# A change to a kernel

A Trainium2 kernel in raw Bass. Each change is traced through the code before it is run; then its result is given, and at the end why.

## The inputs

From the reference program:

~~~python
kernel_name = 'mk_seq_postln_d1_jaxref_r4_1a34f2'
~~~

The reference program's inputs, by name, type and shape:

~~~text
L0_attn_x: float32 [4, 1024, 256]
L0_attn_Wq: float32 [256, 256]
L0_attn_Wk: float32 [256, 256]
L0_attn_Wv: float32 [256, 256]
L0_attn_Wo: float32 [256, 256]
L0_ffn_ln_w: float32 [256]
L0_ffn_ln_b: float32 [256]
L0_ffn_router_w: float32 [256, 8]
L0_ffn_gate_w: float32 [8, 256, 512]
L0_ffn_up_w: float32 [8, 256, 512]
L0_ffn_down_w: float32 [8, 512, 256]
L0_ffn_sh_gate: float32 [256, 512]
L0_ffn_sh_up: float32 [256, 512]
L0_ffn_sh_down: float32 [512, 256]
~~~

## The kernel

This version passes the check below. Parts that the changes do not touch are left out, as marked.

~~~python
from contextlib import ExitStack
import itertools
import concourse.bass as bass
# ... lines 4 to 9 stand in the diff
ACT = mybir.ActivationFunctionType
X = mybir.AxisListType.X
P = 128
BATCH, SEQ, D = 4, 1024, 256
HEADS = 16
DK = D // HEADS
TOKENS = BATCH * SEQ
DC = D // P
BLOCK = 512
BT = BLOCK // P
BLOCKS = TOKENS // BLOCK
TILES = TOKENS // P
SEQ_TILES = SEQ // P
GROUP = 4
GROUPS = HEADS // GROUP
UNITS = BATCH * GROUPS
GD = GROUP * DK
# ... lines 27 to 37 stand in the diff
REGION = TOKENS + P
HALF = P // 2
SPLITS = 5
FULLS = 31
LISTED = FULLS + SPLITS - 1
# ... lines 43 to 45 left out
SQUARE = 32
def wait(eng, semaphore, value):
    if not isinstance(value, int) or value > 0:
        eng.wait_ge(semaphore, value)
def stand(eng, marker):
    eng.sem_inc(marker, 1)
# ... lines 52 to 54 left out
    def sb(self, name, shape, dtype=F32):
        return self.ctx.enter_context(self.nc.sbuf_tensor(name, shape, dtype))
    def ps(self, name, shape, dtype=F32):
        return self.ctx.enter_context(self.nc.psum_tensor(name, shape, dtype))
    def sem(self, name):
        return self.ctx.enter_context(self.nc.semaphore(name))
class Unit:
    RING = 3
    def __init__(self, i, slot, turn):
        self.i, self.slot, self.turn = i, slot, turn
    def ahead(self, k):
        return Unit(self.i + k, (self.slot + k) % self.RING, self.turn + (self.slot + k) // self.RING)
    def exists(self):
        return not isinstance(self.i, int) or self.i < UNITS
    @staticmethod
    def number(i):
        return Unit(i, i % Unit.RING, i // Unit.RING)
def each_unit(step):
    for i in range(UNITS):
        step(Unit.number(i))
OWN_STEPS = 8
# ... lines 76 to 87 stand in the diff
        work += [width[s], 2 * width[s], width[s - 1]]
    until = [round(len(pieces) * d / sum(work)) for d in itertools.accumulate(work)]
    early = len(pieces) - until[3 * OWN_STEPS - 1]
    places = []
    for begin, end in zip([0] + until, until):
        places.append([(k + early) % len(pieces) for k in range(begin, end)])
    return steps, pieces, places, early
def bank_plan(pieces, places, early):
    users = [("piece", 0, n) for n in range(len(pieces))]
    users += [("piece", 1, n) for n in range(2)] + [("max", 0, 0)] + [("piece", 1, n) for n in range(2, early)]
    for u in range(UNITS):
        for s in range(len(places) // 3):
            of = u + (1 if s < OWN_STEPS else 2)
            for slot in range(3 * s, 3 * s + 3):
                if slot == 28 and u + 1 < UNITS:
                    users.append(("max", u + 1, 0))
                users += [("piece", of, n) for n in places[slot] if of < UNITS]
    free = users.index(("piece", UNITS - 1, len(pieces) - 1)) + 1
    bank = {user: at % Maxima.BANKS if at < free else Maxima.BANKS - 1 for at, user in enumerate(users)}
    last, previous = {}, {}
    for user in users:
        previous[user] = last.get(bank[user])
        last[bank[user]] = user
    return bank, previous
class Maxima:
    BANKS = 3
    def __init__(self, nc, early, b, scratch, ident):
        self.nc, self.scratch, self.ident = nc, scratch, ident
        ring = Unit.RING
# ... lines 117 to 137 stand in the diff
        self.normed = b.sem("normed")
        self.pool_stood, self.dve_stood = b.sem("pool_stood_a"), b.sem("dve_stood_a")
        self.max_ps = None
    def bank(self, kind, u, n):
# ... lines 142 to 160 stand in the diff
            return
        kind, u, n = user
        if kind == "piece":
            pe.wait_ge(self.piece_reduced, self.PIECES * u + n + 1)
        elif kind == "max":
            pe.wait_ge(self.neg_copied, u + 1)
        else:
            pe.wait_ge(self.normed, 2 * u + n + 1)
    def find_max(self, pe, u, which):
        if not u.exists():
# ... lines 171 to 189 stand in the diff
            return
        pe.wait_ge(self.combined, u.i + 1)
        self.bank_free(pe, "max", u.i, 0)
        self.nc.tensor.transpose(self.bank("max", u.i, 0)[:GROUP * SEQ_TILES, :P],
                                 self.maxima[:, u.slot, 0].rearrange("p h t -> p (h t)"),
                                 self.ident[:]).then_inc(self.max_turned, 1)
    def negate(self, act, u):
# ... lines 197 to 203 stand in the diff
        if not u.exists():
# ... lines 205 to 261 stand in the diff
    PAIRS = 2 * BLOCKS
    RING = 4
    LATE = 8
    until = [(k + 1) * (PAIRS - LATE) // PAIRS for k in range(PAIRS - 1)] + [PAIRS]
    values_after = [range(begin, end) for begin, end in zip([0] + until, until)]
    stacks_until = [min(max(0, 2 * (k - 2)), 2 * m.STACK_DMAS) for k in range(PAIRS)]
    stacks_after = [range(begin, end) for begin, end in zip([0] + stacks_until, stacks_until)]
    with ExitStack() as ctx:
        b = Bufs(nc, ctx)
        w_qk = b.sb("w_qk", [P, 2, DC, D])
        w_v = b.sb("w_v", [P, DC, D])
        tables = b.sb("tables", [P, 2, 4, BLOCK])
# ... lines 274 to 281 stand in the diff
        warm = b.sb("warm", [P, P])
        warm_made = b.sem("warm_made")
# ... lines 284 to 287 left out
        tables_in = b.sem("tables_in")
        x_loaded = [b.sem(f"x_loaded{i}") for i in range(BLOCKS)]
# ... lines 290 to 297 stand in the diff
        block = ctx.enter_context(nc.Block(no_gpsimd_drain=True))
        @block.sync
        def _(sp):
            def load_x(i):
                sp.dma_start(x_t[:, i], x_cols[:, :, i * BLOCK:(i + 1) * BLOCK]).then_inc(x_loaded[i], 16)
            def store(k):
                i, which = k // 2, k % 2
                batch, odd = i // 2, i % 2
                sp.wait_ge(low_ready, k + 1)
                for g in range(GROUPS):
                    dst = scratch["qk"][which][batch * GROUPS + g].rearrange("n (e r) t -> n e r t", e=2)
                    sp.dma_start(dst[:, :, :, odd * BLOCK:(odd + 1) * BLOCK].rearrange("n e r t -> r n e t"),
                                 parts[g * 32:(g + 1) * 32, k % RING]).then_inc(stored[k % RING], 16)
            def load_tables(which):
                now = slice(2 * which, 2 * which + 2)
                sp.dma_start(tables[:, 0, now], io["tables"][:, 0, now]).then_inc(first_tables_in[which], 16)
# ... lines 314 to 320 left out
            load_x(1)
            sp.dma_start(tables[:, 1], io["tables"][:, 1]).then_inc(tables_in, 16)
# ... lines 323 to 328 stand in the diff
                    for r in range(RING):
                        sp.wait_ge(stored[r], 16 * GROUPS)
                for n in stacks_after[k]:
                    m.load(sp, second if n >= m.STACK_DMAS else first, [n % m.STACK_DMAS])
            m.load(sp, second, range(stacks_until[-1] - m.STACK_DMAS, m.STACK_DMAS))
            m.send_neg(sp, first)
            sp.wait_ge(wo_in, 16)
            for r in range(RING):
                sp.wait_ge(stored[r], 16 * GROUPS * PAIRS // RING)
        @block.tensor
        def _(pe):
            def pair(k):
                i, which = k // 2, k % 2
# ... lines 342 to 350 left out
            def half_values(k, t):
                i, half = k // 2, k % 2
                wait(pe, v_kept, k - 1)
                for c in range(DC):
                    at = (2 * half + t) * P
# ... lines 356 to 365 left out
            for k in range(PAIRS):
# ... lines 367 to 370 left out
                pair(k)
                if k == PAIRS - 1:
# ... lines 373 to 375 left out
                        pe.wait_ge(wv_in, 16)
                    values(n)
# ... lines 378 to 384 stand in the diff
            until = [(k + 1) * m.PIECES // (len(halves) + 1) for k in range(len(halves))]
            for begin, end, (n, t) in zip([0] + until, until, halves):
                m.find_max(pe, first, range(begin, end))
                half_values(n, t)
            m.find_max(pe, first, range(until[-1], m.PIECES))
            m.find_max(pe, second, range(2))
            m.turn_max(pe, first)
            halves = [(n, t) for n in late[-2:] for t in range(2)]
            until = [2 + (k + 1) * (m.EARLY - 2) // (len(halves) + 1) for k in range(len(halves))]
            for begin, end, (n, t) in zip([2] + until, until, halves):
                m.find_max(pe, second, range(begin, end))
                half_values(n, t)
            m.find_max(pe, second, range(until[-1], m.EARLY))
        @block.scalar
        def _(act):
# ... lines 400 to 409 stand in the diff
                act.wait_ge(v_done, k + 1)
                dst = v_all[:, batch * GROUPS:(batch + 1) * GROUPS, odd * BT + 2 * half:odd * BT + 2 * half + 2]
                nc.scalar.copy(dst.rearrange("p g t e -> p t g e"),
                               v_ps[:, k % 2].rearrange("p t (g e) -> p t g e", g=GROUPS)).then_inc(v_kept, 1)
            for k in range(PAIRS):
                high(k)
                for n in values_after[k] if k < PAIRS - 1 else ():
                    keep_v(n)
# ... lines 418 to 424 stand in the diff
            for n in values_after[PAIRS - 1][-2:]:
                keep_v(n)
        @block.vector
        def _(dve):
            def turn(k):
                i, which = k // 2, k % 2
                dve.wait_ge(qk_done, k + 1)
                wide = [P, 2, BLOCK]
                cos = tables[:, i % 2, 2 * which].unsqueeze(1).to_broadcast(wide)
                sin = tables[:, i % 2, 2 * which + 1].unsqueeze(1).to_broadcast(wide)
                nc.vector.tensor_tensor(cosed[:, k % 2], qk_ps[:, k % 2], cos, ALU.mult)
                wait(dve, rot_ready, k)
# ... lines 437 to 444 stand in the diff
            nc.vector.memset(warm[:], 0.0).then_inc(warm_made, 1)
            for k in range(PAIRS):
# ... lines 447 to 452 left out
            dve.wait_ge(m.wide_made, 1)
            m.reduce(dve, first, range(m.PIECES))
            m.combine(dve, first)
            m.reduce(dve, second, range(m.EARLY - 2))
        @block.gpsimd
        def _(pool):
            nc.gpsimd.memset(keep["ident"][:], 0.0).then_inc(ident_half, 1)
            pool.wait_ge(ident_half, 1)
            nc.gpsimd.affine_select(out=keep["ident"][:], in_=keep["ident"][:], compare_op=ALU.not_equal, fill=1.0,
                                    base=0, pattern=[[-1, P]], channel_multiplier=1).then_inc(ident_made, 1)
            pool.wait_ge(ident_made, 1)
# ... lines 464 to 482 stand in the diff
    dim = np.arange(0, DK, 2, dtype=np.float32)
    inv_freq = (np.float32(1.0) / np.power(np.float32(THETA), dim / np.float32(DK))).astype(np.float32)
    angle = np.arange(SEQ, dtype=np.float32)[None, :] * inv_freq[:, None]
    pair = np.arange(P) // GROUP % (DK // 2)
    cos, sin = np.cos(angle)[pair], np.sin(angle)[pair]
    scale = np.float32(DK ** -0.5)
    both = np.stack([cos * scale, sin * scale, cos, sin], axis=1).astype(np.float32)
    return np.ascontiguousarray(both.reshape(P, 4, 2, BLOCK).transpose(0, 2, 1, 3))
def rope_order():
    return [(g * GROUP + h) * DK + 2 * j + e
            for e in range(2) for g in range(GROUPS) for j in range(DK // 2) for h in range(GROUP)]
class Front:
# ... lines 495 to 498 left out
    def __init__(self, nc, io, keep, scratch, b):
        self.nc, self.io, self.scratch, self.ident, self.wo_t = nc, io, scratch, keep["ident"], keep["wo_t"]
# ... lines 501 to 509 left out
        self.heads = b.sb("heads_in", [P, 2, DC, BLOCK])
# ... lines 511 to 521 left out
        self.row = b.sb("row", [P, 2, BT, D])
# ... lines 523 to 533 left out
        self.first = b.sb("first", [P, BT])
# ... lines 535 to 541 left out
        self.before = b.sb("before", [P, P], BF16)
# ... lines 543 to 567 left out
        self.dve_stood, self.pool_stood = b.sem("dve_stood"), b.sem("pool_stood")
# ... lines 569 to 576 left out
    def normalise(self, dve, u, c):
# ... lines 578 to 582 left out
        wait(dve, self.heads_stored[c], 16 * GROUP * u.i)
        rows = self.out_t[:].rearrange("p (b e) -> p b e", e=SQUARE)
        nc.vector.reciprocal(self.recip[:, c], rows[:, :, DK]).then_inc(self.recip_done, 1)
# ... lines 586 to 589 left out
    def store_heads(self, sp, u, c):
# ... lines 591 to 593 left out
        rows = self.scratch["heads"][u.i, c].rearrange("(b i) (h d) -> h i b d", i=SQUARE, h=GROUP)
        for h in range(GROUP):
            sp.dma_start(rows[h], self.heads_out[SQUARE * h:SQUARE * (h + 1), c]).then_inc(self.heads_stored[c], 16)
    def load(self, sp, i, batch, odd):
# ... lines 598 to 600 left out
        for g in range(GROUPS):
            for half in range(GD // SQUARE):
                c, a = divmod(g * GD + half * SQUARE, P)
                sp.dma_start(self.heads[a:a + SQUARE, odd, c].rearrange("i (b j) -> i b j", j=SQUARE),
                             self.scratch["heads"][batch * GROUPS + g, odd].rearrange(
                                 "(b i) (k j) -> k i b j", i=SQUARE, j=SQUARE)[half]).then_inc(self.heads_in[odd], 16)
    def times_wo(self, pe, i, batch, odd, tiles=range(BT)):
# ... lines 608 to 645 left out
    def turn_heads(self, dve, i, batch, odd):
        dve.wait_ge(self.heads_in[odd], 16 * GROUPS * GD // SQUARE * (batch + 1))
        wait(dve, self.wo_done, i)
        self.nc.vector.transpose(self.heads_t[:].rearrange("p c n -> p (c n)"),
                                 self.heads[:, odd].rearrange("p c n -> p (c n)")).then_inc(self.heads_turned, 1)
    def keep_xf(self, act, copy, i, batch, odd):
        act.wait_ge(self.xf_turned, i + 1)
        wait(act, self.up_done, BT * (i - 1))
        copy(self.xf_t[:, odd], self.front_ps[:]).then_inc(self.xf_t_kept, 1)
# ... lines 655 to 763 left out
    def make_consts(self, pool):
# ... lines 765 to 768 left out
        nc.gpsimd.iota(self.number_i[:], pattern=[[0, BT], [1, EXPERTS]], base=0,
                       channel_multiplier=0).then_inc(self.const_step, 1)
        nc.gpsimd.iota(self.token_i[:], pattern=[[P, BT]], base=0, channel_multiplier=1).then_inc(self.const_step, 1)
        nc.gpsimd.iota(self.tail_token_i[:], pattern=[[0, 1]], base=TOKENS, channel_multiplier=1).then_inc(self.const_step, 1)
        nc.gpsimd.iota(self.region_i[:], pattern=[[REGION, EXPERTS]], base=0, channel_multiplier=0).then_inc(self.const_step, 1)
        nc.gpsimd.iota(self.slot_i[:], pattern=[[1, LISTED]], base=0, channel_multiplier=0).then_inc(self.const_step, 1)
        nc.gpsimd.memset(self.ones_e[:], 1.0).then_inc(self.const_step, 1)
        nc.gpsimd.memset(self.tail_row[:], 0.0).then_inc(self.const_step, 1)
        nc.gpsimd.memset(self.row[:], 0.0).then_inc(self.const_step, 1)
# ... lines 778 to 781 left out
        nc.gpsimd.affine_select(out=self.before[:], in_=self.before[:], compare_op=ALU.is_gt, fill=0.0, base=0,
                                pattern=[[1, P]], channel_multiplier=-1).then_inc(self.const_step, 1)
        pool.wait_ge(self.const_step, self.CONSTS)
    def fill_tails(self, sp):
        sp.wait_ge(self.const_step, self.CONSTS)
        for e in range(EXPERTS):
            first = slice(e * REGION, e * REGION + P)
            sp.dma_start(self.scratch["rows"][first], self.tail_row[:, :D]).then_inc(self.row_tails_set, 16)
            sp.dma_start(self.scratch["sums"][first], self.tail_row[:]).then_inc(self.sum_tails_set, 16)
# ... lines 791 to 809 left out
def attend(nc, io, keep, scratch):
    ident, v_all, m, f = keep["ident"], keep["v_all"], keep["maxima"], keep["front"]
# ... lines 812 to 814 left out
    RING = Unit.RING
    steps, places = m.steps, m.places
    STEPS = len(steps)
    DIAGONAL = [s for s, (c, mt, _) in enumerate(steps) if mt >= BT * c]
    k_stack, q_stack, normed = m.k_stack, m.q_stack, m.normed
    with ExitStack() as ctx:
        b = Bufs(nc, ctx)
        probs = b.sb("probs", [P, RING, GROUP, BLOCK])
        v_ones = b.sb("v_ones", [P, RING, SEQ_TILES, GROUP, 2 * DK])
        scores_ps = b.ps("scores_ps", [P, 2, 2, BLOCK])
# ... lines 825 to 828 left out
        pool_stood = m.pool_stood
# ... lines 830 to 832 left out
        def _(sp):
# ... lines 834 to 838 left out
            def step(u):
# ... lines 840 to 846 left out
                if u.i in (GROUPS + 4, GROUPS + 6):
                    for c in range(2):
                        sp.wait_ge(heads_stored[c], 16 * GROUP * GROUPS)
# ... lines 850 to 857 left out
        @block.tensor
        def _(pe):
# ... lines 860 to 872 stand in the diff
                if isinstance(u.i, int) and u.i < 0:
                    return
                c, mt, n0 = steps[s]
                if s == 0:
                    pe.wait_ge(v_grouped, u.i + 1)
                if mt == 0:
# ... lines 879 to 883 left out
                last_of_chunk = s + 1 == STEPS or steps[s + 1][0] != c
                for h in range(GROUP):
                    last = nc.tensor.matmul(out_ps[32 * h:32 * h + 32, n0:], v_ones[:, u.slot, mt, h],
                                            probs[:, s % RING, h, n0:], start=(mt == 0), stop=last_of_chunk)
                last.then_inc(pv_done, 1)
            def step(u):
                for s in range(STEPS):
                    behind = u if s else u.ahead(-1)
                    ahead = u.ahead(1) if s < OWN_STEPS else u.ahead(2)
                    if (u.i, s) == OPEN["times_wo"]:
                        pe.wait_ge(m.piece_reduced, m.PIECES * UNITS)
# ... lines 895 to 905 left out
                        f.times_wo(pe, 0, 0, 0, range(BT // 2))
                    if (u.i, s) == (OPEN["times_wo"][0], OPEN["times_wo"][1] + 1):
# ... lines 908 to 914 stand in the diff
        @block.scalar
        def _(act):
# ... lines 917 to 925 stand in the diff
                    return
                act.wait_ge(pv_done, STEPS * u.i + (BT if c == 0 else STEPS))
                wait(act, out_turned, 2 * u.i + c)
                nc.scalar.copy(f.out_sb[:], out_ps[:]).then_inc(out_copied, 1)
# ... lines 930 to 939 left out
            copy_out(Unit.number(UNITS - 1), 1)
# ... lines 941 to 974 left out
        def _(pool):
            for r in range(RING):
                nc.gpsimd.memset(v_ones[:, r], 1.0).then_inc(v_filled, 1)
            def group_v(u):
# ... lines 979 to 981 left out
                pool.wait_ge(v_filled, min(u.i + 1, RING))
                stand(pool, pool_stood)
                nc.gpsimd.tensor_copy(v_ones[:, u.slot, :, :, :DK],
                                      v_all[:, u.i].rearrange("p t (h d) -> p t h d", h=GROUP)).then_inc(v_grouped, 1)
            def drop_later_keys(u, s):
                c, mt, n0 = steps[s]
                pool.wait_ge(exp_done, 2 * (STEPS * u.i + s) + 2)
                stand(pool, pool_stood)
                tile = probs[:, s % RING, :, n0:n0 + P]
                nc.gpsimd.affine_select(out=tile, in_=tile, compare_op=ALU.is_ge, fill=0.0, base=0,
                                        pattern=[[0, GROUP], [1, P]], channel_multiplier=-1).then_inc(masked, 1)
            def step(u):
                for s in range(STEPS):
                    if s in DIAGONAL:
                        drop_later_keys(u, s)
                    if s == 8:
                        group_v(u.ahead(1))
# ... lines 999 to 1005 stand in the diff
                    if (u.i, s) == OPEN["scale"]:
                        f.make_rstd(pool, 0, 1)
            group_v(Unit.number(0))
# ... lines 1009 to 1014 left out
def feed(nc, io, keep, scratch, out):
    ident, wo_t, gate_w, up_w, down_w = keep["ident"], keep["wo_t"], keep["gate"], keep["up"], keep["down"]
    f = keep["front"]
    ROW_RING, SUM_RING = 4, 3
# ... lines 1019 to 1023 left out
    dve_stood, pool_stood = f.dve_stood, f.pool_stood
    xf_made, xf_t_kept, placed = f.xf_made, f.xf_t_kept, f.placed
    row_made, token_used = f.row_made, f.token_used
    rows_scattered, sums_scattered, row = f.rows_scattered, f.sums_scattered, f.row
    with ExitStack() as ctx:
# ... lines 1029 to 1038 left out
        tiles = b.sb("tiles", [P, EXPERTS])
        ends = b.sb("ends", [P, EXPERTS])
        starts = b.sb("starts", [P, EXPERTS])
        slot = b.sb("slot", [P, LISTED])
        begun = b.sb("begun", [P, LISTED, EXPERTS])
        owner = b.sb("owner", [P, LISTED])
        base = b.sb("base", [P, LISTED])
# ... lines 1046 to 1050 left out
        half = b.sb("half", [P, 2 * SPLITS])
# ... lines 1052 to 1057 left out
        rows = b.sb("rows_in", [P, ROW_RING, D])
# ... lines 1059 to 1092 left out
        def block_down(i, t):
            second = t == 1 or (t == BT - 1 and isinstance(i, int) and i == BLOCKS - 1)
# ... lines 1095 to 1115 left out
        def _(sp):
            sp.dma_start(sh_down[:], io["sh_down"].rearrange("(c p) n -> p c n", p=P)).then_inc(down_in, 16)
            sp.wait_ge(f.heads_stored[0], 16 * GROUP * (UNITS - 1))
            sp.wait_ge(f.heads_stored[1], 16 * GROUP * (UNITS - 1))
            def step(batch):
# ... lines 1121 to 1124 left out
                if isinstance(batch, int) and batch == 0:
                    f.store_heads(sp, Unit.number(UNITS - 1), 1)
                    sp.wait_ge(f.heads_stored[0], 16 * GROUP * UNITS)
                    sp.wait_ge(f.heads_stored[1], 16 * GROUP * UNITS)
# ... lines 1129 to 1151 left out
            def load_sums(j):
# ... lines 1153 to 1157 left out
                if is_split(j):
                    for h in range(2):
                        k = 2 * (j - SPLIT_FROM) + h
                        start = sp.value_load(half_source_i[0:1, k:k + 1], min_val=0, max_val=EXPERTS * REGION - P)
                        sp.dma_start(sums[h * HALF:(h + 1) * HALF, j % SUM_RING],
                                     scratch["sums"][bass.ds(start, HALF)]).then_inc(sums_in[j % SUM_RING], 16)
# ... lines 1164 to 1166 left out
                sp.dma_start(sums[:, j % SUM_RING], scratch["sums"][bass.ds(start, P)]).then_inc(
# ... lines 1168 to 1183 left out
        def _(pe):
# ... lines 1185 to 1262 left out
            def expert_down(j):
                if j != 1:
                    pe.wait_ge(added, TILES + max(j - 1, 0))
                if is_split(j):
# ... lines 1267 to 1269 left out
                    for c in range(IC):
                        for q in range(P // SQUARE):
                            at = c * P + q * SQUARE
# ... lines 1273 to 1328 left out
        def _(act):
# ... lines 1330 to 1333 left out
            def copy_gate(j):
# ... lines 1335 to 1337 left out
                if is_split(j):
                    act.wait_ge(halves_made, 1)
                    for h in range(2):
# ... lines 1341 to 1343 left out
                        nc.scalar.copy(gate_now[:, h], gate_w[:, e]).then_inc(gate_copied, 1)
# ... lines 1345 to 1348 left out
                nc.scalar.copy(gate_now[:, w % 2], gate_w[:, e]).then_inc(gate_copied, 1)
            def keep_split(j):
# ... lines 1351 to 1353 left out
                nc.scalar.copy(silu[:, j % 2], front_ps[:, 0]).then_inc(split_kept, 1)
            def copy_down(j):
# ... lines 1356 to 1363 left out
                nc.scalar.copy(down_now[:, 0], down_w[:, e]).then_inc(down_copied[0], 1)
# ... lines 1365 to 1406 left out
        def _(dve):
# ... lines 1408 to 1425 left out
            def turn_rows(j):
# ... lines 1427 to 1431 left out
                nc.vector.transpose(rows_t[:, j % 2], rows[:, j % ROW_RING]).then_inc(rows_turned, 1)
# ... lines 1433 to 1452 left out
            def make_tables():
# ... lines 1454 to 1477 left out
                nc.vector.tensor_copy(source_i[:], base[:]).then_inc(sources_made, 1)
# ... lines 1479 to 1592 left out
            def normalise(j):
                dve.wait_ge(slot_rstd_made, j + 1)
                dve.wait_ge(slot_moments_made, j + 1)
                nc.vector.tensor_scalar(final[:, j % 2], final[:, j % 2], slot_moments[:, j % 2, 0:1],
                                        slot_rstd[:, j % 2:j % 2 + 1], ALU.subtract, ALU.mult).then_inc(final_made, 1)
# ... lines 1598 to 1615 left out
        def _(pool):
            def scatter_rows(i, odd):
# ... lines 1618 to 1620 left out
                for t in range(BT):
                    nc.gpsimd.indirect_dma_start(
                        scratch["rows"], bass.IndirectOffsetOnAxis(place_i[:, odd, t:t + 1], 0),
                        row[:, odd, t], None).then_inc(rows_scattered[odd], 16)
# ... lines 1625 to 1672 left out
            scatter_out(SLOTS - 1)
            pool.wait_ge(out_stored[0], 16 * ((SLOTS + 1) // 2))
# ... lines 1675 to 1681 stand in the diff
    }
    with ExitStack() as ctx:
        b = Bufs(nc, ctx)
        keep = {
            "ident": b.sb("ident", [P, P]),
# ... lines 1687 to 1690 left out
        with ExitStack() as early_ctx:
            early = Bufs(nc, early_ctx)
            keep["maxima"] = Maxima(nc, early, b, scratch, keep["ident"])
            keep["qk_ps"] = early.ps("qk_ps", [P, 2, 2, BLOCK])
# ... lines 1695 to 1697 left out
        keep["v_all"] = shared[:].rearrange("p (u t e) -> p u t e", u=UNITS, t=SEQ_TILES)
        keep["down"] = shared[:].rearrange("p (e c d) -> p e c d", e=EXPERTS, c=IC)
        with ExitStack() as banks_ctx:
            keep["maxima"].max_ps = Bufs(nc, banks_ctx).ps("max_ps", [P, Maxima.BANKS, BLOCK])
# ... lines 1702 to 1731 left out
~~~

## The check

Each version is built for the chip and then run in the instruction-level simulator with its race detector on. The run must end, and the outputs must be finite and agree with the reference within bounds. A version can fail by a data race, a semaphore race, a deadlock, NaN or inf, wrong values, a read of memory that it has not written, or a refusal by the build. The simulator fills memory that was never written with NaN and refuses most reads of bytes that still belong to an earlier tile.

## Change 1, to the kernel above

~~~diff
--- before.py
+++ after.py
@@ -4,6 +4,7 @@
 from concourse import mybir
 import numpy as np
 F32 = mybir.dt.float32
+F32R = mybir.dt.float32r
 BF16 = mybir.dt.bfloat16
 I32 = mybir.dt.int32
 ALU = mybir.AluOpType
@@ -27,11 +28,14 @@
 THETA = 10000.0
 EPS = 1e-5
 NEG = -3.0e38
-PARTS = 3
-K_PART = [0, 0, 1, 1, 0, 2]
-Q_PART = [0, 1, 0, 1, 2, 0]
+PARTS = 2
+K_PART = [0, 0, 1]
+Q_PART = [0, 1, 0]
 ROWS = DK * len(K_PART)
 ROWS_MAX = ROWS + PARTS
+SIDES = 2
+SIDE = P // SIDES
+PER_SIDE = GROUP // SIDES
 EXPERTS = 8
 INNER = 512
 IC = INNER // P
@@ -76,12 +80,15 @@
 def attend_plan():
     order = [[0, 3, 2, 1], [0, 4, 5, 6, 7, 1, 2, 3]]
     steps = [(c, mt, max(mt - BT * c, 0) * P) for c in range(2) for mt in order[c]]
-    pieces = []
+    by_side = [PER_SIDE * side + k for k in range(PER_SIDE) for side in range(SIDES)]
+    pieces = [(PER_SIDE * side, PER_SIDE, [(0, 0), (BT, 1)], P) for side in range(SIDES)]
     for t in range(SEQ_TILES):
         for chunk in range(t // BT + 1):
             keys = min((t + 1) * P - chunk * BLOCK, BLOCK)
-            heads = {P: 4, 2 * P: 2}.get(keys, 1)
-            pieces += [(h, heads, t, chunk, keys) for h in range(0, GROUP, heads)]
+            if keys == 2 * P:
+                pieces += [(PER_SIDE * side, PER_SIDE, [(t, chunk)], keys) for side in range(SIDES)]
+            elif keys > 2 * P:
+                pieces += [(h, 1, [(t, chunk)], keys) for h in by_side]
     width = [BLOCK - n0 for _, _, n0 in steps]
     work = []
     for s in range(len(steps)):
@@ -117,21 +124,20 @@
         self.steps, self.pieces, self.places, self.EARLY = attend_plan()
         self.PIECES = len(self.pieces)
         self.bank_at, self.previous = bank_plan(self.pieces, self.places, self.EARLY)
-        self.STACK_DMAS = 2 * len(K_PART)
-        self.k_stack = early.sb("k_stack", [P, ring, GROUP, SEQ], BF16)
-        self.q_stack = early.sb("q_stack", [P, ring, GROUP, SEQ], BF16)
+        self.STACK_DMAS = 2 * len(K_PART) * SIDES
+        self.k_stack = early.sb("k_stack", [P, ring, PER_SIDE, SEQ])
+        self.q_stack = early.sb("q_stack", [P, ring, PER_SIDE, SEQ])
         self.maxima = early.sb("maxima", [P, ring, 2, GROUP, SEQ_TILES])
         self.neg_max = early.sb("neg_max", [GROUP * SEQ_TILES, P])
-        self.neg_rest = early.sb("neg_rest", [GROUP * SEQ_TILES, P])
-        self.neg_parts = early.sb("neg_parts", [GROUP * SEQ_TILES, PARTS, P], BF16)
-        self.ident_bf = early.sb("ident_bf", [P, P], BF16)
-        self.mask = early.sb("mask", [P, P], BF16)
+        self.neg_parts = early.sb("neg_parts", [GROUP * SEQ_TILES, PARTS, P])
+        self.ident_bf = early.sb("ident_bf", [P, SIDES, P], BF16)
+        self.mask = early.sb("mask", [P, SIDES, P], BF16)
         self.mask_wide = early.sb("mask_wide", [P, BLOCK])
         self.masked_out = early.sb("masked_out", [P, 6, BLOCK], BF16)
         self.loaded = [b.sem(f"stacks_loaded{r}") for r in range(ring)]
         self.neg_loaded = b.sem("neg_loaded")
         self.consts_half, self.consts_made = b.sem("consts_half"), b.sem("consts_made")
-        self.k_ones, self.wide_made = b.sem("k_ones"), b.sem("wide_made")
+        self.ones_made, self.k_ones, self.wide_made = b.sem("ones_made"), b.sem("k_ones"), b.sem("wide_made")
         self.piece_done, self.piece_reduced = b.sem("piece_done"), b.sem("piece_reduced")
         self.combined, self.max_turned = b.sem("combined"), b.sem("max_turned")
         self.neg_copied, self.neg_split = b.sem("neg_copied"), b.sem("neg_split")
@@ -142,19 +148,32 @@
         return self.max_ps[:, self.bank_at[kind, u, n]]
     def load(self, sp, u, which):
         for n in which:
+            which, rest = divmod(n, len(K_PART) * SIDES)
+            e, side = divmod(rest, SIDES)
             stack, part, src = ((self.k_stack, K_PART, self.scratch["qk"][1]),
-                                (self.q_stack, Q_PART, self.scratch["qk"][0]))[n // len(K_PART)]
-            e = n % len(K_PART)
-            sp.dma_start(stack[e * DK:(e + 1) * DK, u.slot].rearrange("d h t -> d (h t)"),
-                         src[u.i, part[e]].rearrange("(d h) t -> d (h t)", h=GROUP)).then_inc(self.loaded[u.slot], 16)
+                                (self.q_stack, Q_PART, self.scratch["qk"][0]))[which]
+            row = side * SIDE + e * DK
+            sp.dma_start(stack[row:row + DK, u.slot].rearrange("d h t -> d (h t)"),
+                         src[u.i, part[e]].rearrange("(d s h) t -> s d (h t)", s=SIDES, h=PER_SIDE)[side]).then_inc(
+                             self.loaded[u.slot], 16)
+    def load_ones(self, sp):
+        sp.wait_ge(self.ones_made, 1)
+        for side in range(SIDES):
+            for n in range(PARTS):
+                row = side * SIDE + ROWS + n
+                runs = Unit.RING * PER_SIDE * SEQ // (PARTS * P)
+                sp.dma_start(self.k_stack[row:row + 1].rearrange("o r h (a c) -> o (r h a) c", c=PARTS * P),
+                             self.neg_parts[:runs].rearrange("p n c -> p (n c)")).then_inc(self.k_ones, 16)
     def send_neg(self, sp, u):
         if not u.exists():
             return
-        for n, steps in enumerate((1, 3, 4)):
-            sp.wait_ge(self.neg_split, 4 * u.i + steps)
-            dst = self.q_stack[ROWS + n:ROWS + n + 1, u.slot]
-            sp.dma_start(dst.rearrange("o h (t c) -> o (h t) c", c=P),
-                         self.neg_parts[:, n]).then_inc(self.neg_loaded, 16)
+        rows = PER_SIDE * SEQ_TILES
+        for n in range(PARTS):
+            sp.wait_ge(self.neg_split, PARTS * u.i + n + 1)
+            for side in range(SIDES):
+                row = side * SIDE + ROWS + n
+                sp.dma_start(self.q_stack[row:row + 1, u.slot].rearrange("o h (t c) -> o (h t) c", c=P),
+                             self.neg_parts[side * rows:(side + 1) * rows, n]).then_inc(self.neg_loaded, 16)
     def bank_free(self, pe, kind, u, n):
         user = self.previous[kind, u, n]
         if user is None:
@@ -171,19 +190,30 @@
             return
         nc = self.nc
         for n in which:
-            h0, heads, t, chunk, keys = self.pieces[n]
+            h0, heads, tiles, keys = self.pieces[n]
             if n == 0:
                 pe.wait_ge(self.loaded[u.slot], 16 * self.STACK_DMAS * (u.turn + 1))
             self.bank_free(pe, "piece", u.i, n)
-            for k in range(heads):
-                part = self.bank("piece", u.i, n)[:, k * keys:(k + 1) * keys]
-                diagonal = chunk == t // BT and heads > 1
-                last = nc.tensor.matmul(part, self.q_stack[:ROWS, u.slot, h0 + k, t * P:(t + 1) * P],
-                                        self.k_stack[:ROWS, u.slot, h0 + k, chunk * BLOCK:chunk * BLOCK + keys],
-                                        start=True, stop=not diagonal)
-                if diagonal:
-                    last = nc.tensor.matmul(part[:, keys - P:], self.ident_bf[:], self.mask[:],
-                                            start=False, stop=True)
+            bank = self.bank("piece", u.i, n)
+            side, first = divmod(h0, PER_SIDE)
+            rows = slice(side * SIDE, side * SIDE + ROWS)
+            for a, (t, chunk) in enumerate(tiles):
+                for k in range(heads):
+                    at = (a * heads + k) * keys
+                    last = nc.tensor.matmul(
+                        bank[:, at:at + keys],
+                        self.q_stack[rows, u.slot, first + k, t * P:(t + 1) * P].bitcast(F32R),
+                        self.k_stack[rows, u.slot, first + k, chunk * BLOCK:chunk * BLOCK + keys].bitcast(F32R),
+                        start=(at == 0), stop=heads == 1)
+            if heads > 1:
+                parts = len(tiles) * heads
+                each = bank[:, :parts * keys].rearrange("p (a k) -> p a k", a=parts)
+                rows = slice(side * SIDE, (side + 1) * SIDE)
+                for half in range(SIDES):
+                    skip = half * SIDE
+                    mask = self.mask[rows, half ^ side, skip:].unsqueeze(1).to_broadcast([SIDE, parts, P - skip])
+                    last = nc.tensor.matmul(each[:, :, keys - P + skip:], self.ident_bf[rows, half ^ side], mask,
+                                            start=False, stop=half == SIDES - 1)
             last.then_inc(self.piece_done, 1)
     def turn_max(self, pe, u):
         if not u.exists():
@@ -197,7 +227,7 @@
         if not u.exists():
             return
         act.wait_ge(self.max_turned, u.i + 1)
-        wait(act, self.neg_split, 4 * u.i)
+        wait(act, self.neg_split, PARTS * u.i)
         self.nc.scalar.mul(self.neg_max[:], self.bank("max", u.i, 0)[:GROUP * SEQ_TILES, :P],
                            -1.0).then_inc(self.neg_copied, 1)
     def reduce(self, dve, u, which):
@@ -205,57 +235,63 @@
             return
         nc = self.nc
         for n in which:
-            h0, heads, t, chunk, keys = self.pieces[n]
+            h0, heads, tiles, keys = self.pieces[n]
             if n == 0:
                 wait(dve, self.max_turned, u.i - 2)
             dve.wait_ge(self.piece_done, self.PIECES * u.i + n + 1)
+            bank = self.bank("piece", u.i, n)
+            t, chunk = tiles[0]
             if chunk == t // BT and heads == 1:
                 wait(dve, self.piece_reduced, self.PIECES * u.i + n - 3)
                 stand(dve, self.dve_stood)
                 nc.vector.tensor_tensor_reduce(
-                    self.masked_out[:, n % 6, :keys], self.bank("piece", u.i, n)[:, :keys],
+                    self.masked_out[:, n % 6, :keys], bank[:, :keys],
                     self.mask_wide[:, BLOCK - keys:], 1.0, NEG, ALU.add, ALU.max,
-                    self.maxima[:, u.slot, chunk, h0:h0 + 1, t]).then_inc(self.piece_reduced, 1)
+                    self.maxima[:, u.slot, chunk, h0:h0 + 1, t - chunk * BT]).then_inc(self.piece_reduced, 1)
                 continue
-            nc.vector.tensor_reduce(self.maxima[:, u.slot, chunk, h0:h0 + heads, t],
-                                    self.bank("piece", u.i, n)[:, :heads * keys].rearrange("p (h k) -> p h k", h=heads),
+            chunks = slice(chunk, chunk + len(tiles))
+            nc.vector.tensor_reduce(self.maxima[:, u.slot, chunks, h0:h0 + heads, t - chunk * BT],
+                                    bank[:, :len(tiles) * heads * keys].rearrange("p (a h k) -> p a h k", a=len(tiles), h=heads),
                                     X, ALU.max).then_inc(self.piece_reduced, 1)
     def combine(self, dve, u):
         if not u.exists():
             return
         dve.wait_ge(self.piece_reduced, self.PIECES * (u.i + 1))
-        both = self.maxima[:, u.slot, :, :, BT:]
-        self.nc.vector.tensor_tensor(both[:, 0], both[:, 0], both[:, 1], ALU.max).then_inc(self.combined, 1)
+        first, second = self.maxima[:, u.slot, 0, :, BT:], self.maxima[:, u.slot, 1, :, :BT]
+        self.nc.vector.tensor_tensor(first, first, second, ALU.max).then_inc(self.combined, 1)
     def split_neg(self, pool, u):
         if not u.exists():
             return
-        nc, n = self.nc, 4 * u.i
-        neg_max, neg_rest, neg_parts = self.neg_max, self.neg_rest, self.neg_parts
+        nc, n = self.nc, PARTS * u.i
+        neg_max, neg_parts = self.neg_max, self.neg_parts
         pool.wait_ge(self.neg_copied, u.i + 1)
-        wait(pool, self.neg_loaded, 16 * PARTS * u.i)
+        wait(pool, self.neg_loaded, 16 * PARTS * SIDES * u.i)
         stand(pool, self.pool_stood)
-        nc.gpsimd.tensor_copy(neg_parts[:, 0], neg_max[:]).then_inc(self.neg_split, 1)
+        nc.gpsimd.tensor_copy(neg_parts[:, 0].bitcast(F32R), neg_max[:]).then_inc(self.neg_split, 1)
         pool.wait_ge(self.neg_split, n + 1)
-        nc.gpsimd.tensor_tensor(neg_rest[:], neg_max[:], neg_parts[:, 0], ALU.subtract).then_inc(self.neg_split, 1)
-        pool.wait_ge(self.neg_split, n + 2)
-        stand(pool, self.pool_stood)
-        nc.gpsimd.tensor_copy(neg_parts[:, 1], neg_rest[:]).then_inc(self.neg_split, 1)
-        pool.wait_ge(self.neg_split, n + 3)
-        nc.gpsimd.tensor_tensor(neg_parts[:, 2], neg_rest[:], neg_parts[:, 1], ALU.subtract).then_inc(self.neg_split, 1)
+        nc.gpsimd.tensor_tensor(neg_parts[:, 1].bitcast(F32R), neg_max[:], neg_parts[:, 0],
+                                ALU.subtract).then_inc(self.neg_split, 1)
     def make_masks(self, pool):
         nc = self.nc
+        nc.gpsimd.memset(self.neg_parts[:], 1.0).then_inc(self.ones_made, 1)
         nc.gpsimd.memset(self.mask[:], 0.0).then_inc(self.consts_half, 1)
-        nc.gpsimd.tensor_copy(self.ident_bf[:], self.ident[:]).then_inc(self.consts_made, 1)
-        pool.wait_ge(self.consts_half, 1)
-        nc.gpsimd.affine_select(out=self.mask[:], in_=self.mask[:], compare_op=ALU.is_ge, fill=NEG, base=0,
-                                pattern=[[-1, P]], channel_multiplier=1).then_inc(self.consts_made, 1)
+        nc.gpsimd.memset(self.ident_bf[:], 0.0).then_inc(self.consts_half, 1)
         nc.gpsimd.memset(self.mask_wide[:], 0.0).then_inc(self.consts_half, 1)
-        pool.wait_ge(self.consts_half, 2)
+        pool.wait_ge(self.consts_half, 3)
+        made = 0
+        for rows, which, shift in ((slice(0, P), 0, 0), (slice(0, SIDE), 1, SIDE), (slice(SIDE, P), 1, 0)):
+            mask, ident = self.mask[rows, which], self.ident_bf[rows, which]
+            wait(pool, self.consts_made, made)
+            made += 2
+            nc.gpsimd.affine_select(out=mask, in_=mask, compare_op=ALU.is_ge, fill=NEG, base=shift,
+                                    pattern=[[-1, P]], channel_multiplier=1).then_inc(self.consts_made, 1)
+            nc.gpsimd.affine_select(out=ident, in_=ident, compare_op=ALU.not_equal, fill=1.0, base=shift,
+                                    pattern=[[-1, P]], channel_multiplier=1).then_inc(self.consts_made, 1)
+        pool.wait_ge(self.consts_made, made)
         tail = self.mask_wide[:, BLOCK - P:]
         nc.gpsimd.affine_select(out=tail, in_=tail, compare_op=ALU.is_ge, fill=NEG, base=0,
                                 pattern=[[-1, P]], channel_multiplier=1).then_inc(self.wide_made, 1)
         pool.wait_ge(self.wide_made, 1)
-        nc.gpsimd.memset(self.k_stack[ROWS:ROWS_MAX], 1.0).then_inc(self.k_ones, 1)
 def project(nc, io, keep, scratch):
     v_all, m, qk_ps = keep["v_all"], keep["maxima"], keep["qk_ps"]
     first, second = Unit.number(0), Unit.number(1)
@@ -274,8 +310,7 @@
         x_t = b.sb("x_t", [P, BLOCKS, DC, BLOCK])
         cosed = b.sb("cosed", [P, 2, 2, BLOCK])
         rot = b.sb("rot", [P, 2, 2, BLOCK])
-        rest = b.sb("rest", [P, 2, 2, BLOCK])
-        parts = b.sb("parts", [P, RING, PARTS, 2, BLOCK], BF16)
+        parts = b.sb("parts", [P, RING, PARTS, 2, BLOCK])
         b.ps("qk_rest", [P, (4 - m.BANKS) * BLOCK])
         sined_ps = b.ps("sined_ps", [P, 2, BLOCK])
         v_ps = b.ps("v_ps", [P, 2, 2, D])
@@ -290,8 +325,7 @@
         ident_half, ident_made = b.sem("ident_half"), b.sem("ident_made")
         qk_done, qk_read = b.sem("qk_done"), b.sem("qk_read")
         v_done, v_kept = b.sem("v_done"), b.sem("v_kept")
-        rot_ready, high_ready, rest_ready, mid_ready, low_ready = (
-            b.sem("rot_ready"), b.sem("high_ready"), b.sem("rest_ready"), b.sem("mid_ready"), b.sem("low_ready"))
+        rot_ready, high_ready, low_ready = b.sem("rot_ready"), b.sem("high_ready"), b.sem("low_ready")
         stored = [b.sem(f"stored{r}") for r in range(RING)]
         dve_stood, pool_stood = b.sem("dve_stood"), b.sem("pool_stood")
         x_cols = io["x_cols"].rearrange("(c p) t -> p c t", p=P)
@@ -323,6 +357,7 @@
             sp.dma_start(keep["wo_t"][:], io["Wo"].rearrange("(c p) o -> p c o", p=P)).then_inc(wo_in, 16)
             for i in range(2, BLOCKS):
                 load_x(i)
+            m.load_ones(sp)
             for k in range(PAIRS):
                 store(k)
                 if k == 3:
@@ -378,7 +413,7 @@
             late = list(values_after[PAIRS - 1])
             for n in late[:2]:
                 values(n)
-            pe.wait_ge(m.consts_made, 2)
+            pe.wait_ge(m.consts_made, 6)
             pe.wait_ge(ident_made, 1)
             pe.wait_ge(qk_read, PAIRS)
             halves = [(n, t) for n in late[2:-2] for t in range(2)]
@@ -400,10 +435,7 @@
             def high(k):
                 act.wait_ge(rot_ready, k + 1)
                 wait(act, stored[k % RING], 16 * GROUPS * (k // RING))
-                nc.scalar.copy(parts[:, k % RING, 0], rot[:, k % 2]).then_inc(high_ready, 1)
-            def mid(k):
-                act.wait_ge(rest_ready, k + 1)
-                nc.scalar.copy(parts[:, k % RING, 1], rest[:, k % 2]).then_inc(mid_ready, 1)
+                nc.scalar.copy(parts[:, k % RING, 0].bitcast(F32R), rot[:, k % 2]).then_inc(high_ready, 1)
             def keep_v(k):
                 i, half = k // 2, k % 2
                 batch, odd = i // 2, i % 2
@@ -418,7 +450,6 @@
                 if k == PAIRS - 2:
                     for n in values_after[PAIRS - 1][:2]:
                         keep_v(n)
-                mid(k)
             for n in values_after[PAIRS - 1][2:-2]:
                 keep_v(n)
             m.negate(act, first)
@@ -437,8 +468,7 @@
                 nc.vector.tensor_tensor(sined_ps[:], qk_ps[:, k % 2], sin, ALU.mult).then_inc(qk_read, 1)
             def add(k):
                 dve.wait_ge(qk_read, k + 1)
-                wait(dve, rest_ready, k - 1)
-                wait(dve, high_ready, k - 1)
+                wait(dve, low_ready, k - 1)
                 nc.vector.tensor_tensor(rot[:, k % 2, 0], cosed[:, k % 2, 0], sined_ps[:, 1], ALU.subtract)
                 nc.vector.tensor_tensor(rot[:, k % 2, 1], cosed[:, k % 2, 1], sined_ps[:, 0],
                                         ALU.add).then_inc(rot_ready, 1)
@@ -464,19 +494,11 @@
             m.make_masks(pool)
             def subtract_high(k):
                 pool.wait_ge(high_ready, k + 1)
-                wait(pool, low_ready, k - 1)
-                nc.gpsimd.tensor_tensor(rest[:, k % 2], rot[:, k % 2], parts[:, k % RING, 0],
-                                        ALU.subtract).then_inc(rest_ready, 1)
-            def subtract_mid(k):
-                pool.wait_ge(mid_ready, k + 1)
-                nc.gpsimd.tensor_tensor(parts[:, k % RING, 2], rest[:, k % 2], parts[:, k % RING, 1],
+                nc.gpsimd.tensor_tensor(parts[:, k % RING, 1].bitcast(F32R), rot[:, k % 2], parts[:, k % RING, 0],
                                         ALU.subtract).then_inc(low_ready, 1)
-            pool.wait_ge(m.k_ones, 1)
             for k in range(PAIRS):
                 subtract_high(k)
-                if k:
-                    subtract_mid(k - 1)
-            subtract_mid(PAIRS - 1)
+            pool.wait_ge(m.k_ones, 16 * PARTS * SIDES)
             pool.wait_ge(low_ready, PAIRS)
             m.split_neg(pool, first)
 def rope_tables():
@@ -860,13 +882,13 @@
             def score(u, s, pair):
                 c, mt, n0 = steps[s]
                 if s == 0 and pair == 0:
-                    pe.wait_ge(m.neg_loaded, 16 * PARTS * (u.i + 1))
+                    pe.wait_ge(m.neg_loaded, 16 * PARTS * SIDES * (u.i + 1))
                 wait(pe, exp_done, 2 * (STEPS * u.i + s) + pair - 1)
-                for k in range(2):
-                    h = 2 * pair + k
-                    last = nc.tensor.matmul(scores_ps[:, pair, k, n0:],
-                                            k_stack[:ROWS_MAX, u.slot, h, mt * P:(mt + 1) * P],
-                                            q_stack[:ROWS_MAX, u.slot, h, c * BLOCK + n0:(c + 1) * BLOCK],
+                for side in range(SIDES):
+                    rows = slice(side * SIDE, side * SIDE + ROWS_MAX)
+                    last = nc.tensor.matmul(scores_ps[:, pair, side, n0:],
+                                            k_stack[rows, u.slot, pair, mt * P:(mt + 1) * P].bitcast(F32R),
+                                            q_stack[rows, u.slot, pair, c * BLOCK + n0:(c + 1) * BLOCK].bitcast(F32R),
                                             start=True, stop=True)
                 last.then_inc(scores_done, 1)
             def times_v(u, s):
@@ -908,7 +930,7 @@
                         f.times_wo(pe, 0, 0, 0, range(BT // 2, BT))
                     times_v(behind, (s - 1) % STEPS)
                     m.find_max(pe, ahead, places[3 * s + 2])
-            pe.wait_ge(m.k_ones, 1)
+            pe.wait_ge(m.k_ones, 16 * PARTS * SIDES)
             each_unit(step)
             f.count_ranks(pe, 0, 0, 0)
             times_v(Unit.number(UNITS - 1), STEPS - 1)
@@ -917,9 +939,10 @@
             def exp(u, s):
                 c, mt, n0 = steps[s]
                 wait(act, pv_done, STEPS * u.i + s - 2)
+                by_pair = probs[:, s % RING].rearrange("q (side pair) t -> q side pair t", side=SIDES)
                 for pair in range(2):
                     act.wait_ge(scores_done, 2 * (STEPS * u.i + s) + pair + 1)
-                    nc.scalar.activation(probs[:, s % RING, 2 * pair:2 * pair + 2, n0:],
+                    nc.scalar.activation(by_pair[:, :, pair, n0:],
                                          scores_ps[:, pair, :, n0:], ACT.Exp).then_inc(exp_done, 1)
             def copy_out(u, c):
                 if isinstance(u.i, int) and u.i < 0:
@@ -999,7 +1022,7 @@
                     if s == 9:
                         m.split_neg(pool, u.ahead(1))
                         if u.i == 0:
-                            pool.wait_ge(m.neg_split, 4 * 2)
+                            pool.wait_ge(m.neg_split, PARTS * 2)
                             f.make_consts(pool)
                     if (u.i, s) == OPEN["norm"]:
                         f.make_rstd(pool, 0, 0)
@@ -1675,7 +1698,7 @@
             pool.wait_ge(out_stored[1], 16 * (SLOTS // 2))
 def layer(nc, io, out):
     scratch = {
-        "qk": [nc.dram_tensor(f"{n}_parts", [UNITS, PARTS, GD, SEQ], BF16).ap() for n in "qk"],
+        "qk": [nc.dram_tensor(f"{n}_parts", [UNITS, PARTS, GD, SEQ], F32).ap() for n in "qk"],
         "heads": nc.dram_tensor("heads_rows", [UNITS, 2, BLOCK, GD], F32).ap(),
         "rows": nc.dram_tensor("expert_rows", [EXPERTS * REGION, D], F32).ap(),
         "sums": nc.dram_tensor("expert_sums", [EXPERTS * REGION, RECORD], F32).ap(),
~~~

### Trace

1. Diff hunks in order.
 - F32R is defined.
 - PARTS becomes 2, K_PART=[0,0,1], Q_PART=[0,1,0]. ROWS=48, ROWS_MAX=50, SIDES=2, SIDE=64, PER_SIDE=2.
 - `attend_plan`: pieces become (h0, heads, tiles, keys).
 - `Maxima`: stacks are [P,3,2,1024] F32, `neg_rest` goes, `neg_parts` is [32,2,128] F32, `ident_bf` and `mask` gain a side axis, semaphore `ones_made` is new.
 - `load`, `load_ones`, `send_neg`, `find_max`, `negate`, `reduce`, `combine`, `split_neg`, `make_masks` are rewritten.
 - `project`: `rest`, `mid` and two semaphores go; `parts` is F32. SP, PE, ACT, DVE and Pool loops are adapted.
 - `attend`: `score`, `exp`, and the `k_ones` and `neg_split` waits. DRAM "qk" becomes F32.

2. Piece count. The two header pieces cover (t=0, chunk 0) and (t=4, chunk 1). Then t=1 gives 2, t=2 gives 4, t=3 gives 4, t=4 gives 4, t=5 gives 4+2, t=6 gives 8, t=7 gives 8. The sum is 38. The old list gave 1+2+4+4+5+6+8+8=38. So `places`, `EARLY` and the bank plan, with its literal slot 28, come out the same.

3. `load`. STACK_DMAS=2*3*2=12, which equals the old 2*6. For n=0: which 0, e 0, side 0, row 0. For n=5: e=2, side=1, row 96, ending at 112. For n=11: Q, same rows. The source "(d s h) t -> s d (h t)" gives 16 rows of 2048 and the destination is [16, 2 heads * 1024]. Scratch rows are d*4+head, since `store` writes e*32+j*4+h, so head=2*side+h. The products are k0q0, k0q1 and k1q0. The wait of 16*12*(turn+1) keeps its value.

4. Ones rows. `runs`=3*2*1024/256=24. The destination is [1,24,256] in row 48, 49, 112 or 113; the source is `neg_parts[:24]` with 256 contiguous floats, shape [24,256]. Does the extra leading 1 matter? The old `send_neg` copied [32,128] into [1,32,128] in the same form. Source bytes come from `memset(self.neg_parts[:], 1.0)`, and SP waits `ones_made` 1. Four DMAs make `k_ones` 64. Could `split_neg` overwrite the source early? Pool has `pool.wait_ge(m.k_ones, 16 * PARTS * SIDES)` before `m.split_neg(pool, first)`. PE waits for 64 too before scoring. Stack loads touch rows 0-47 and 64-111 only, so the two sets are disjoint. SP reaches this with no dependency on PE or ACT, and Pool reaches the memset before its loop, so there is no cycle.

5. Masks. Out[m,n] is the sum over r of ident[r,m]*mask[r,n].
 - Side 0, half 0: plane 0, rows 0-63, m=r.
 - Side 0, half 1: plane 1, rows 0-63, base 64, so m=64+r; columns below 64 need no mask there, hence `skip`.
 - Side 1, half 0: plane 1, rows 64-127, base 0, so m=r-64 if the select counts channels from the operand's first partition. The Trainium skill does not say how it counts; the base values only make sense that way.
 - Side 1, half 1: plane 0, rows 64-127, m=r.
 Each m is covered once; zeros times -3e38 stay zero. `consts_half` reaches 3 and is waited at 3; `consts_made` goes 2, 4, 6 and PE waits 6.

6. PSUM in `find_max`. Header piece: columns start at 0,128,256,384; the first has start=True and the rest False. The Trainium skill's PSUM page says that the first clears the whole bank's bits over the quadrants written (M=128, all four), so the later three overwrite and the mask matmuls then add. For keys=256: starts 0 and 256, then masks at the last 128 columns of each half. Mask N=4*128=512 at most, within one bank. For single-head pieces at=0 and start=True.

7. Row tiles. K=48 or 64 at partition 0 or 64 gives different row tiles. The same page says two row tiles may not write one bank at the same time. Within one piece every matmul has one side. The next piece takes another bank, and reuse goes through `piece_reduced`. In `score`, side 0 and side 1 write `scores_ps[:, pair, 0]` and `scores_ps[:, pair, 1]`, each 2 KiB, hence two banks. Both operands of each matmul start at the same partition.

8. `reduce` and `combine`. Header piece, side 1: out is maxima[slot, 0:2, 2:4, 0], shape [P,2,2]; input (a h k) reduces to [P,2,2]. Chunk 1 lands at t-4, so t=4..7 occupies 0..3; chunk 0 occupies 0..7. `combine` takes [0,:,4:] with [1,:,:4], and `turn_max` reads plane 0, all 32 columns written. The slot-reuse wait on `max_turned` u-2 covers unit u-3. `masked_out` waits n-3, which finishes piece n-4, enough for six slots.

9. Negated maxima. Pool makes two increments per unit: the first waits `neg_loaded` 64u, the second waits 2u+1. SP waits 2u+1 and 2u+2 and sends four DMAs. Rows side*16 to side*16+15 are heads 2*side and 2*side+1 times 8 tiles, shape [16,128], matching [1,16,128]. PE waits 64(u+1). Could unit u+1's DMAs fill u's count? They need `neg_split` above 2(u+1), which follows Pool's wait for 64(u+1), so they cannot. ACT's `negate` waits 2u before rewriting `neg_max`.

10. `project` without `rest`. For k=0, `high` writes parts[0,0], Pool waits `high_ready` 1 and writes parts[0,1], SP waits `low_ready` 1. For k=2, DVE rewrites rot[0] after `low_ready` 1, and that subtraction had waited on ACT's copy, so both readers are covered. For k=4, ACT waits `stored[0]` 64, and Pool's write comes after `high_ready` 5. At k=15 `low_ready` ends at 16. Removing `mid` leaves no waiter on `mid_ready` or `rest_ready` in the printed lines.

11. `score` and `exp`. Head=2*side+pair. `probs` viewed as (side pair) gives [P,2,512-n0] for a pair, matching `scores_ps[:, pair, :, n0:]`. `times_v` still reads `probs` by head. Scores take rows side*64 to side*64+49, all written: 48 loaded and 2 of ones on the K side, 48 and 2 maxima parts on the Q side. Rows 50-63 are never read.

12. Space. `parts` grows 24 to 32 KiB, `rest` drops 8 KiB. Stacks stay 24 KiB each. The small tiles go from 512+768+256+256 to 1024+512+512, up 256 bytes. The total cannot be formed from the printed lines.

13. Operand legality. Matmul operands are viewed as F32R. Their values come from ACT and Pool writes with F32R output, carried by F32-to-F32 DMAs, which involve no cast; the ones are exact. A builder rule about who may produce an F32R operand is not stated by the Trainium skill. Two rounded parts with the small cross product dropped should keep close to the old three-part accuracy.

14. Weighing. No printed line gives a race, cycle or unwritten read. The riskiest new access is the reuse of `neg_parts` as the source of ones, closed by Pool's wait for `k_ones` 64. What remains is F32R acceptance, the channel origin of the select at partition 64, and 256 bytes of space. The forecast is a pass.

Verdict before the run: it passes the check (chance of passing: 82 in 100).

### Result

The version passed the check. It also gave the right result on a Trainium2 chip.

## Why change 1 passed

A near version failed with a data race:

~~~text
RaceCondition: Serialization hazard (Pool instruction with Q7 core 4 reading SBUF partitions 64-79 then Pool instruction with Q7 core 0 reading SBUF partitions 64-79): the earlier instruction is Pool instruction #13 and engine Pool is only synchronized with Pool instructions through #11 when the current instruction issues; two Q7 cores both reading, or both writing, the same 16 SBUF partitions at the same time can corrupt data and hang the Pool engine (seen on trn2 hardware). Make the Pool engine wait for the earlier instruction's completion before it issues the current one.
Earlier instruction:
[cut]
~~~

From that version to this one:

~~~diff
--- before.py
+++ after.py
@@ -205,5 +205,5 @@
                         self.q_stack[rows, u.slot, first + k, t * P:(t + 1) * P].bitcast(F32R),
                         self.k_stack[rows, u.slot, first + k, chunk * BLOCK:chunk * BLOCK + keys].bitcast(F32R),
-                        start=True, stop=heads == 1)
+                        start=(at == 0), stop=heads == 1)
             if heads > 1:
                 parts = len(tiles) * heads
@@ -279,10 +279,14 @@
         nc.gpsimd.memset(self.mask_wide[:], 0.0).then_inc(self.consts_half, 1)
         pool.wait_ge(self.consts_half, 3)
+        made = 0
         for rows, which, shift in ((slice(0, P), 0, 0), (slice(0, SIDE), 1, SIDE), (slice(SIDE, P), 1, 0)):
             mask, ident = self.mask[rows, which], self.ident_bf[rows, which]
+            wait(pool, self.consts_made, made)
+            made += 2
             nc.gpsimd.affine_select(out=mask, in_=mask, compare_op=ALU.is_ge, fill=NEG, base=shift,
                                     pattern=[[-1, P]], channel_multiplier=1).then_inc(self.consts_made, 1)
             nc.gpsimd.affine_select(out=ident, in_=ident, compare_op=ALU.not_equal, fill=1.0, base=shift,
                                     pattern=[[-1, P]], channel_multiplier=1).then_inc(self.consts_made, 1)
+        pool.wait_ge(self.consts_made, made)
         tail = self.mask_wide[:, BLOCK - P:]
         nc.gpsimd.affine_select(out=tail, in_=tail, compare_op=ALU.is_ge, fill=NEG, base=0,
~~~

The easiest place to break is `make_masks`, where consecutive Pool instructions change their start partition. The selects on `slice(0, P)` give partitions 64-79 to Q7 core 4. Those on `slice(SIDE, P)` start at 64 and give the same partitions to core 0.

The rule comes from the message: two cores must not both read, or both write, the same 16 partitions at once. The Trainium skill's "GPSIMD Engine Reference" supports it, stating that consecutive Pool instructions are no barrier between cores.

The near version had no wait between selects. Its message pairs core 4, then core 0, on partitions 64-79. Instruction #13 is likely a plane 0 select and the later one the first select of the third pair; the message names neither.

Here `wait(pool, self.consts_made, made)` asks for 4 before the third pair, which needs all four earlier selects complete. `pool.wait_ge(self.consts_made, made)` asks for 6 before the `mask_wide` select, which starts at 0 and returns 64-79 to core 4. Removing that last wait alone was not run.

The kernel before the change had a similar shift, a memset of `k_stack[ROWS:ROWS_MAX]` from partition 96. The waits on `wide_made` and `k_ones` bracketed it.

The trace in hindsight. The forecast was right. Step 5 came nearest: it walked the three select pairs and gave `consts_made` as 2, 4, 6. It used those values only for PE's wait and never asked what Pool's own waits between the selects protect. Step 14 therefore ranked the `neg_parts` reuse as the riskiest access and left the Q7 core shift unexamined. The result settles three open doubts: the F32R operands are accepted, the selects at partition 64 give masks that pass, and the added 256 bytes fit. Step 13 rested on a guess about accuracy and about builder rules. Step 12 could not form the space total because allocations are left out.

To carry over. When a change adds Pool compute instructions whose operands start at a different partition from their Pool neighbours, map each 16-partition group to its Q7 core from each start. Check for a completion wait wherever the core for a shared group changes, on the way in and on the way back.
